# A change to a kernel

A Trainium2 kernel in raw Bass. Each change is traced through the code before it is run; then its result is given, and at the end why.

## The inputs

From the reference program:

~~~python
kernel_name = 'mk_sandwich_d1_jaxref_r4_7a4c79'
_drawn_inputs = setup_inputs
def setup_inputs(seed: int=0):
    np.random.seed(seed)
    _w = jnp.asarray
    def _L0_attn_setup():
        import jax, jax.numpy as jnp
        import numpy as np
        B, N, D = (8, 256, 256)
        H = 16
        HD = D // H
        key = jax.random.key(seed)
        ks = jax.random.split(key, 5)
        s = 0.02
        return {'x': jax.random.normal(ks[0], (B, N, D), dtype=jnp.float32), 'w_attn': jax.random.normal(ks[1], (D, 3 * D), dtype=jnp.float32) * s, 'b_attn': jnp.zeros((3 * D,), dtype=jnp.float32), 'w_proj': jax.random.normal(ks[2], (D, D), dtype=jnp.float32) * s, 'b_proj': jnp.zeros((D,), dtype=jnp.float32)}
    _L0_attn_in = _L0_attn_setup()
    def _L0_ffn_setup():
        import jax, jax.numpy as jnp
        import numpy as np
        D_IN, D_HID = (256, 1024)
        def _ternary(key, shape):
            return jax.random.randint(key, shape, -1, 2).astype(jnp.float32)
        def _tlin(x, w, s):
            return jnp.einsum('bsi,oi->bso', x, w) * s
        key = jax.random.key(seed)
        ks = jax.random.split(key, 12)
        inv = lambda fan: 1.0 / np.sqrt(fan).astype(np.float32)
        return {'x': jax.random.normal(ks[0], (4, 512, D_IN), dtype=jnp.float32), 'w1_w': _ternary(ks[1], (D_HID, D_IN)), 'w1_s': jax.random.uniform(ks[2], (D_HID,), dtype=jnp.float32) * inv(D_IN), 'w2_w': _ternary(ks[3], (D_HID, D_IN)), 'w2_s': jax.random.uniform(ks[4], (D_HID,), dtype=jnp.float32) * inv(D_IN), 'h1_w': _ternary(ks[5], (D_HID, D_HID)), 'h1_s': jax.random.uniform(ks[6], (D_HID,), dtype=jnp.float32) * inv(D_HID), 'h2_w': _ternary(ks[7], (D_HID, D_HID)), 'h2_s': jax.random.uniform(ks[8], (D_HID,), dtype=jnp.float32) * inv(D_HID), 'w3_w': _ternary(ks[9], (D_IN, D_HID)), 'w3_s': jax.random.uniform(ks[10], (D_IN,), dtype=jnp.float32) * inv(D_HID)}
    _L0_ffn_in = _L0_ffn_setup()
    _d = {'L0_attn_x': _L0_attn_in['x'], 'L0_attn_w_attn': _L0_attn_in['w_attn'], 'L0_attn_b_attn': _L0_attn_in['b_attn'], 'L0_attn_w_proj': _L0_attn_in['w_proj'], 'L0_attn_b_proj': _L0_attn_in['b_proj'], 'L0_ffn_w1_w': _L0_ffn_in['w1_w'], 'L0_ffn_w1_s': _L0_ffn_in['w1_s'], 'L0_ffn_w2_w': _L0_ffn_in['w2_w'], 'L0_ffn_w2_s': _L0_ffn_in['w2_s'], 'L0_ffn_h1_w': _L0_ffn_in['h1_w'], 'L0_ffn_h1_s': _L0_ffn_in['h1_s'], 'L0_ffn_h2_w': _L0_ffn_in['h2_w'], 'L0_ffn_h2_s': _L0_ffn_in['h2_s'], 'L0_ffn_w3_w': _L0_ffn_in['w3_w'], 'L0_ffn_w3_s': _L0_ffn_in['w3_s']}
    _x0 = _d['L0_attn_x']
    _d['L0_attn_x'] = jax.random.normal(jax.random.fold_in(jax.random.key(seed), 1), (1, 4096, 256), dtype=_x0.dtype)
    del _x0
    return _d
def setup_inputs(seed=0):
    import zlib
    import numpy as np
    out = dict(_drawn_inputs(seed))
    spreads = {'L0_attn_b_attn': (0.0, 0.1), 'L0_attn_b_proj': (0.0, 0.1)}
    factors = {}
    for name, (base, spread) in spreads.items():
        noise = np.random.default_rng([zlib.crc32(name.encode()), seed]).standard_normal(out[name].shape)
        drawn = base * np.exp(spread * noise) if base else spread * noise
        out[name] = jnp.asarray(drawn.astype(out[name].dtype))
    for name, factor in factors.items():
        out[name] = (out[name] * factor).astype(out[name].dtype)
    return out
~~~

## The kernel

This version passes the check below. Parts that the changes do not touch are left out, as marked.

~~~python
from contextlib import ExitStack
import concourse.bass as bass
from concourse import mybir
F32 = mybir.dt.float32
BF = mybir.dt.bfloat16
FR = mybir.dt.float32r
I32 = mybir.dt.int32
ALU = mybir.AluOpType
ACT = mybir.ActivationFunctionType
AX = mybir.AxisListType
T = 4096
D = 256
H = 16
HD = 16
F = 1024
CW = 512
NC = T // CW
GH = 4
NG = H // GH
SLOTS = 4
PBN = 8
LSTEP = 3
ORDERS = [[0, 1, 2, 3, 4, 5, 6, 7], [6, 0, 7, 1, 5, 2, 4, 3],
          [3, 4, 2, 5, 1, 7, 0, 6], [7, 6, 5, 4, 3, 2, 1, 0]]
RATE = 1.5
LEAD = 6.0
LEAD_END = 9.0
PIECE = 1.2
STB = [0, 1, 2]
MXB = [3, 5]
# ... lines 31 to 36 stand in the diff
QPART = [0, 1, 0]
ROWS = 48
UNITS = [(g, c) for g in range(NG) for c in ORDERS[g]]
NU = len(UNITS)
LENGTH = [4 * c + 4 for _, c in UNITS]
BEGIN = [sum(LENGTH[:u]) for u in range(NU + 1)]
# ... lines 43 to 48 stand in the diff
class Lane:
    def __init__(self, e):
        self.e = e
        self.seen = {}
    def wait_ge(self, sem, value):
        if self.seen.get(sem.name, 0) < value:
            self.e.wait_ge(sem, value)
            self.seen[sem.name] = value
def row_max_times():
    clock = [0.0]
    for u, (g, c) in enumerate(UNITS):
        for kt in range(LENGTH[u]):
            clock.append(clock[-1] + 0.1 + 1.6 * (1 - max(0, kt - 4 * c) / 4))
    def to_clock(t):
        i = min(max(int(t // 1), 0), len(clock) - 2)
        return clock[i] + (t - i) * (clock[i + 1] - clock[i])
    def to_step(v):
        i = sum(x <= v for x in clock[1:-1])
        return i + (v - clock[i]) / (clock[i + 1] - clock[i])
    due = []
    until = float("inf")
    for u in range(NU - 1, NC - 1, -1):
        until = min(until, to_clock(BEGIN[u]) - (LEAD_END if u >= NU - 5 else LEAD))
        low = to_clock(max(BEGIN[NC - 1] - MARGIN, BEGIN[u - 3] + 2))
        n = PIECES[u]
        start = max(until - (PIECE * n + 1.0) / RATE, low)
        due += [start + (until - start) * i / n for i in range(n - 1, -1, -1)]
        until = start
    due = [to_step(v) for v in due[::-1]]
    for i in range(1, len(due)):
        due[i] = max(due[i], due[i - 1])
    for u in range(NC - 1, -1, -1):
# ... lines 81 to 88 stand in the diff
    turns, loads, unloaded = [], [], []
    def advance(upto):
        nonlocal chunk, called, queued, at
        said = ""
        t = min(at, upto)
        while True:
            while chunk < NC:
                first = ends[chunk - 1] if chunk else -40
                per = 16 if chunk else 24
                if called >= per * (t - first) / (ends[chunk] - first) and t < ends[chunk]:
# ... lines 99 to 111 left out
    step = 0
# ... lines 113 to 115 left out
        for kt in range(LENGTH[u]):
# ... lines 117 to 129 left out
def inputs(turned, projected):
    yield from turned(0)
    for c in range(NC):
        ahead = turned(c + 1) if c + 1 < NC else iter(())
        for _ in projected(c):
            yield
            for _ in range(3):
                next(ahead, None)
        yield
def build(nc, x, w_attn, b_attn, b_qk, w_proj, b_proj, w1t, w1_s, w2t, w2_s, h1t, h1_s, h2t, h2_s,
          w3t, w3_s, ident, out):
    scr = nc.dram_tensor("qk_parts", (2, 2 * D, T), F32, kind="Internal").ap()
    mscr = nc.dram_tensor("row_max", (NG * NC, 2, GH * CW), F32, kind="Internal").ap()
# ... lines 143 to 150 left out
    with ctx:
        def sb(name, shape, dt=F32):
            return ctx.enter_context(nc.sbuf_tensor(name, shape, dt))
        def sem(name):
            return ctx.enter_context(nc.semaphore(name))
        base = -(-nc.sbuf_base // 32) * 32
        sb("area", [128, 18432 + 16384 + 8192 + 8704])
        def at(name, first, n, dt=F32):
# ... lines 159 to 161 left out
        ks = at("ks", A1, 16384, FR)
# ... lines 163 to 170 left out
        har = at("har", A2, 8192, FR)
        xtr = at("xtr", A3, 4096, FR)
        late3 = at("late3", A3 + 4352, 4352)
        wlr = at("wlr", A0 + 14336 + 3072, 1024, FR)
        acc = sb("acc", [128, 44])
        accs = sb("accs", [128, 1])
# ... lines 177 to 185 stand in the diff
        stats = sb("stats", [128, 4, 6])
        mv = sb("mv", [128, 4, 2])
        ve = sb("ve", [128, 4])
        rstd = sb("rstd", [128, 4])
        half = sb("half", [128, 4])
        mp = sb("mp", [128, 2, GH, 4, NC])
        mm = sb("mm", [128, 16])
        m1 = sb("m1", [16, 2, 128], FR)
        ps = ctx.enter_context(nc.psum_tensor("ps", [128, 8, 512], F32))
        KS = ks[:, :].rearrange("p (b h t) -> p b h t", b=2, h=2)
        QS = qs[:, :].rearrange("p (s h t) -> p s h t", s=SLOTS, h=2)
        PB = pb[:, :].rearrange("p (n t) -> p n t", n=PBN)
# ... lines 198 to 205 left out
        INT = [b[1] for b in bufs]
# ... lines 207 to 213 left out
        WP = tail[:, 0:512].rearrange("p (k n) -> p k n", k=2)
# ... lines 215 to 220 left out
        STG = [tail[:, 1024 + 512 * i:1536 + 512 * i] for i in range(2)]
        LO = wst[:, 0:512]
        HI = wst[:, 512:1024]
        XX = [late3[:, 1024 * b:1024 + 1024 * b].rearrange("p (i d) -> p i d", i=4)
              for b in range(2)]
        YY = late3[:, 2048:3072].rearrange("p (i d) -> p i d", i=4)
        OT = late3[:, 3072:4096].rearrange("p (k t) -> p k t", k=2)
# ... lines 228 to 234 left out
        HA = [har[:, 4096 * i:4096 * i + 4096].rearrange("p (k t) -> p k t", k=8) for i in range(2)]
# ... lines 236 to 239 left out
        s_c = sem("s_c")
        s_g = sem("s_g")
# ... lines 242 to 252 left out
        s_lo = sem("s_lo")
# ... lines 254 to 257 left out
        s_ql = [sem(f"s_q{s}") for s in range(SLOTS)]
        s_ap = sem("s_ap")
        s_mx = sem("s_mx")
        s_mt = sem("s_mt")
        s_ms = sem("s_ms")
        s_mw = [sem("s_mw0"), sem("s_mw1")]
# ... lines 264 to 269 stand in the diff
        s_wx = [sem("s_wx0"), sem("s_wx1")]
        s_wh = sem("s_wh")
        s_wb = sem("s_wb")
        s_wa = sem("s_wa")
        s_wd = sem("s_wd")
# ... lines 275 to 307 left out
        turns, q_loads = beats()
# ... lines 309 to 311 left out
        def st_done(u):
            return 4 * BEGIN[u + 1]
# ... lines 314 to 317 left out
        def split_tiles():
            n = 0
            for name, src, res in (("w1", w1t, W1), ("w2", w2t, W2), ("h1", h1t, H1),
                                   ("h2", h2t, None), ("w3", w3t, W3)):
                K, N = src.shape
                kk, nn = max(1, 512 // N), min(512, N)
                for k in range(0, K // 128, kk):
                    for j in range(0, N, nn):
                        yield n, name, src, res, kk, slice(k, k + kk), slice(j, j + nn)
                        n += 1
        def part(a, ks, js):
            return a.rearrange("(k p) n -> p k n", p=128)[:, ks, js]
# ... lines 330 to 336 stand in the diff
                r = taken % len(MXB)
                taken += 1
                bank_of[what] = ps[:, MXB[r]:MXB[r] + 2, :]
                w.wait_ge(*ring_free[r])
                return r, bank_of[what]
            def turned(c):
# ... lines 343 to 346 left out
                r, bank = take(("turn", c))
                for k in range(2):
                    for i in range(4):
                        mm_ = e.transpose(bank[:, k, 128 * i:128 * i + 128],
                                          INX[c % 2][:, i, 128 * k:128 * k + 128], idf[:, :])
                mm_.then_inc(s_tr, 1)
                ring_free[r] = (s_xt, c + 1)
                yield
            def projected(c):
                for kind, f in stages():
                    if kind == "qk":
# ... lines 358 to 361 left out
                        for k in range(2):
                            mm_ = e.matmul(bank[:, 0, :], wa[:, k, 128 * f:128 * f + 128],
                                           INT[c % 2][:, k, :], start=(k == 0), stop=(k == 1))
                        mm_.then_inc(s_qk, 1)
                    if kind == "v":
                        r, bank = take(("v", c, f))
                        ring_free[r] = (s_ve, 4 * c + f + 2)
                        for i in (f, f + 1):
                            for k in range(2):
                                mm_ = e.matmul(bank[:, i % 2, 0:D], INT[c % 2][:, k, 128 * i:128 * i + 128],
                                               wa[:, k, 2 * D:3 * D], start=(k == 0),
                                               stop=(k == 1))
                            mm_.then_inc(s_v, 1)
                    yield
            def pieces():
                n = 0
                for u, (g, c) in enumerate(UNITS):
                    for p in range(2):
                        for qt in range(4):
                            for k in range(c + 1):
                                wide = CW if k < c else 128 * (qt + 1)
                                w.wait_ge(s_ql[u % SLOTS], 96 * (u // SLOTS + 1))
                                w.wait_ge(s_kl[g], 96 * (k + 1))
                                r, bank = take(("piece", n))
                                for j in range(2):
                                    rows = slice(64 * j, 64 * j + ROWS)
                                    mm_ = e.matmul(
                                        bank[:, j, 0:wide],
                                        QS[rows, u % SLOTS, p, 128 * qt:128 * qt + 128],
# ... lines 391 to 410 stand in the diff
                yield
                for i in range(4):
                    w.wait_ge(s_on, 2 * n + 2)
                    w.wait_ge(s_wl, 96)
                    r, bank = take(("proj", n, i))
                    for k in range(2):
                        mm_ = e.matmul(bank[:, 0, 0:D], OT[:, k, 128 * i:128 * i + 128],
                                       WP[:, k, :], start=(k == 0), stop=(k == 1))
                    mm_.then_inc(s_pj, 1)
                    yield r, (s_y, 4 * n + i + 1)
            def values(step, u, kt):
# ... lines 422 to 427 stand in the diff
                    mm_ = e.matmul(ps[32 * h:32 * h + HD + 1, OUB, off:CW],
                                   V[:, kt, GH * g + h, :], PB[:, (4 * step + h) % PBN, off:CW],
                                   start=(kt == 0), stop=(kt == 4 * c + 3),
                                   tile_position=(0, 32 * h))
                mm_.then_inc(s_pv, 1)
            chunks, maxima = inputs(turned, projected), pieces()
            def beat(n):
                for kind in turns[n]:
                    next(chunks if kind == "c" else maxima)
            early = iter(())
            def early_front():
                for _ in range(12 + 14):
                    yield
                for said in front_a(0, take):
                    if said:
                        ring_free[said[0]] = said[1]
                    yield
            step = 0
            late = None
            for u, (g, c) in enumerate(UNITS):
                for kt in range(LENGTH[u]):
                    beat(3 * step)
                    off = 128 * max(0, kt - 4 * c)
                    for p in range(2):
                        w.wait_ge(s_mr[u % SLOTS], 32 * (u // SLOTS + 1))
                        w.wait_ge(s_ql[u % SLOTS], 96 * (u // SLOTS + 1))
                        w.wait_ge(s_kl[g], 96 * (kt // 4 + 1))
                        n = 4 * step + 2 * p
                        for j in range(2):
                            rows = slice(64 * j, 64 * j + ROWS + 2)
                            if n + j >= len(STB):
                                w.wait_ge(s_ex, n + j + 1 - len(STB))
# ... lines 460 to 474 stand in the diff
                    late = (step, u, kt)
                    step += 1
                    if u == NU - 4 and kt == 0:
                        w.wait_ge(s_fl, 1)
                        r, bank = take("flag")
                        e.matmul(bank[0:1, 0, 0:1], accs[:, :], one[:, :], start=True,
                                 stop=True).then_inc(s_fl, 1)
                        ring_free[r] = (s_fl, 3)
                        early = early_front()
                    next(early, None)
# ... lines 485 to 489 left out
            w.wait_ge(s_ex, NSC)
            w.wait_ge(s_oc, NU)
            for r in range(len(MXB)):
                w.wait_ge(*ring_free[r])
        def tensor_late(e, general):
# ... lines 495 to 498 left out
            def take(what):
                nonlocal taken
                r = taken % 8
                taken += 1
                bank_of[what] = ps[:, r, :]
                if free8[r]:
                    w.wait_ge(*free8[r])
                return r, bank_of[what]
# ... lines 507 to 510 left out
            def front_b(n):
                for k in range(2):
                    w.wait_ge(s_yr, 4 * n + 4)
                    r, bank = take(("back", n, k))
                    for i in range(4):
                        mm_ = e.transpose(bank[:, 128 * i:128 * i + 128],
                                          YY[:, i, 128 * k:128 * k + 128], idf[:, :])
                    mm_.then_inc(s_t3, 1)
                    free8[r] = (s_c4, 2 * n + k + 1)
            def front_a(n):
                yield
                yield
                for i in range(4):
                    w.wait_ge(s_on, 2 * n + 2)
                    r, bank = take(("proj", n, i))
                    for k in range(2):
                        mm_ = e.matmul(bank[:, 0:D], OT[:, k, 128 * i:128 * i + 128], WP[:, k, :],
                                       start=(k == 0), stop=(k == 1))
                    mm_.then_inc(s_pj, 1)
                    free8[r] = (s_y, 4 * n + i + 1)
                    yield
            def product(what, W, m, src, nk, ready):
# ... lines 533 to 536 left out
                for k in range(nk):
                    w.wait_ge(*ready(k))
                    e.matmul(bank, W[:, k, ms], src[0][:, k, :], start=(k == 0), stop=False)
                    if general:
                        w.wait_ge(s_wr, 16 * lows_used)
                        mm_ = e.matmul(bank, rest[:, k, :], src[0][:, k, :], start=False,
                                       stop=False)
                        if k == nk - 1:
                            mm_.then_inc(s_wf, 1)
                    mm_ = e.matmul(bank, W[:, k, ms], src[1][:, k, :], start=False,
                                   stop=(k == nk - 1))
                mm_.then_inc(s_mm, 1)
# ... lines 549 to 551 left out
            for n in range(NC):
# ... lines 553 to 575 left out
                for i in range(4):
                    r, bank = take(("w3", n, i))
                    isl = slice(128 * i, 128 * i + 128)
                    for k in range(8):
# ... lines 580 to 584 left out
                        if general:
                            w.wait_ge(s_wr, 16 * lows_used)
                            mm_ = e.matmul(bank[:, 0:D], HA[0][:, k, isl], rest[:, k % 4, :],
                                           start=False, stop=False)
                            if k % 4 == 3:
                                mm_.then_inc(s_wf, 1)
                        mm_ = e.matmul(bank[:, 0:D], HA[1][:, k, isl], W3[:, k, :], start=False,
                                       stop=(k == 7))
                    mm_.then_inc(s_l4, 1)
                    free8[r] = (s_z, 4 * n + i + 1)
        def vector_program(e):
            w = Lane(e)
            norms = 0
            def norm_steps(tiles):
# ... lines 599 to 606 left out
                    e.bn_aggr(mv[:, i, :], stats[:, i, :]).then_inc(s_ag, 1)
                yield
                w.wait_ge(s_ag, 4 * n + 4)
                e.tensor_scalar(ve[:, :], mv[:, :, 0:2].rearrange("p i c -> p c i")[:, 1, :], EPS,
                                None, ALU.add).then_inc(s_vv, 1)
                yield
# ... lines 613 to 621 stand in the diff
                yield from norm_steps([X[:, i, :] for i in range(4)])
                yield
                for i in range(4):
                    w.wait_ge(s_pw, norms)
                    e.tensor_scalar(X[:, i, :], X[:, i, :], mv[:, i, 0:1], rstd[:, i:i + 1],
                                    ALU.subtract, ALU.mult).then_inc(s_xn, 1)
                    yield
                yield
            def projected(c):
                b = c % 2
                for kind, f in stages():
                    if kind == "v":
# ... lines 634 to 640 stand in the diff
                                bv.rearrange("p (h d) -> p h d", h=H), ALU.add).then_inc(s_ve, 1)
                    yield
            def pieces():
                n = 0
                for u, (g, c) in enumerate(UNITS):
                    for p in range(2):
                        for qt in range(4):
                            for k in range(c + 1):
                                wide = CW if k < c else 128 * (qt + 1)
                                w.wait_ge(s_ap, n + 1)
                                e.tensor_reduce(mp[:, u % 2, 2 * p:2 * p + 2, qt, k],
                                                bank_of["piece", n][:, :, 0:wide], AX.X,
# ... lines 653 to 667 stand in the diff
                e.tensor_scalar(m1[:, 0, :], bank[0:16, 0, 0:128], -1.0, None,
                                ALU.mult).then_inc(s_ms, 1)
                w.wait_ge(s_ms, 3 * u + 2)
                e.scalar_tensor_tensor(out=m1[:, 1, :], in0=bank[0:16, 0, 0:128], scalar=-1.0,
                                       in1=m1[:, 0, :].bitcast(F32), op0=ALU.mult,
                                       op1=ALU.subtract).then_inc(s_ms, 1)
            def front_a(n):
                b = n % 2
                X = XX[b]
# ... lines 677 to 694 left out
                for i in range(4):
                    w.wait_ge(s_pw, norms)
                    e.tensor_scalar(YY[:, i, :], YY[:, i, :], mv[:, i, 0:1], rstd[:, i:i + 1],
                                    ALU.subtract, ALU.mult).then_inc(s_yn, 1)
                    yield
                for i in range(4):
                    w.wait_ge(s_yn, 4 * n + 4)
                    e.tensor_tensor(X[:, i, :], X[:, i, :], YY[:, i, :], ALU.add).then_inc(s_res, 1)
# ... lines 703 to 705 left out
                for i in range(4):
                    w.wait_ge(s_pw, norms)
                    e.tensor_scalar(YY[:, i, :], X[:, i, :], mv[:, i, 0:1], rstd[:, i:i + 1],
                                    ALU.subtract, ALU.mult).then_inc(s_yr, 1)
# ... lines 710 to 714 left out
            def early_front():
                for _ in range(12):
                    yield
                reciprocal(0)
                for _ in range(14):
                    yield
                yield from front_a(0)
            chunks, maxima = inputs(turned, projected), pieces()
# ... lines 723 to 725 left out
            early = iter(())
            step = 0
            for u in range(NU):
                for kt in range(LENGTH[u]):
# ... lines 730 to 732 left out
                    if u == NU - 4 and kt == 0:
                        w.wait_ge(s_wa, NS)
                        e.tensor_reduce(accs[:, :], acc[:, :], AX.X, ALU.add).then_inc(s_fl, 1)
# ... lines 736 to 743 left out
            def two_parts(bank, dst, n, j, m):
                w.wait_ge(s_sp, 24 * n + j + 1)
                e.tensor_tensor(dst[1][:, m, :], bank, dst[0][:, m, :],
                                ALU.subtract).then_inc(s_sq, 1)
            def front_b(n):
                b = n % 2
                for k in range(2):
                    w.wait_ge(s_c3, 2 * n + k + 1)
                    e.tensor_tensor(XT[b][1][:, k, :], bank_of["back", n, k], XT[b][0][:, k, :],
                                    ALU.subtract).then_inc(s_c4, 1)
# ... lines 754 to 817 left out
        def scalar_program(e):
# ... lines 819 to 846 left out
            def split():
                for n, name, src, res, kk, ks, js in split_tiles():
                    flat = lambda a: a.rearrange("p (k n) -> p k n", k=kk)
                    yield
                    w.wait_ge(s_wx[n % 2], 16 * (n // 2 + 1))
                    w.wait_ge(s_scr[0], 128)
                    w.wait_ge(s_scr[1], 128)
                    w.wait_ge(s_v, 32)
                    if res is None and n > H2_TILES[0]:
                        w.wait_ge(s_we, 16 * (n - H2_TILES[0]))
                    e.copy(flat(HI) if res is None else res[:, ks, js],
                           flat(STG[n % 2])).then_inc(s_wh, 1)
                    yield
                    yield
                    w.wait_ge(s_wb, n + 1)
                    e.activation(STG[n % 2], LO, ACT.Abs,
                                 accum_out=acc[:, n:n + 1]).then_inc(s_wa, 1)
                    yield
# ... lines 865 to 867 left out
            chunks, maxima, weights = inputs(turned, projected), maxima_none(), split()
# ... lines 869 to 871 left out
            step = 0
            for u, (g, c) in enumerate(UNITS):
                for kt in range(LENGTH[u]):
                    off = 128 * max(0, kt - 4 * c)
                    beat(3 * step)
                    for p in range(2):
                        for h in (2 * p, 2 * p + 1):
                            n = 4 * step + h
                            w.wait_ge(s_sT, n + 1)
                            if step >= 2:
                                w.wait_ge(s_pv, step - 1)
                            e.activation(PB[:, n % PBN, off:CW], ps[:, STB[n % len(STB)], off:CW],
                                         ACT.Exp, scale=HD ** -0.5).then_inc(s_ex, 1)
# ... lines 885 to 905 left out
            for n in range(NC):
# ... lines 907 to 932 left out
                    two_parts(bank, HA, n, 16 + m, m)
                if n + 1 < NC:
                    front_b(n + 1)
        def gpsimd_program(e):
            w = Lane(e)
# ... lines 938 to 958 stand in the diff
                root(c)
# ... lines 960 to 974 stand in the diff
                        w.wait_ge(s_hi, 4 * c + f + 1)
                        if c or f:
                            w.wait_ge(s_lo, 4 * c + f)
                        low = TP[c % 2][:, 1, f, :]
# ... lines 979 to 997 stand in the diff
            def dma(dst, src):
                dst, src = (a.bitcast(F32) if a.dtype == FR else a for a in (dst, src))
                return e.dma_start(dst, src)
            dma(idf[:, :], ident).then_inc(s_id, 16)
            dma(wa, w_attn.rearrange("(k p) n -> p k n", p=128)).then_inc(s_w, 16)
            dma(ba[:, :], b_qk).then_inc(s_w, 16)
            dma(bv, b_attn[2 * D:3 * D].rearrange("(a n) -> a n", a=1)
                .to_broadcast([128, D])).then_inc(s_w, 16)
            def load_x(c):
                if c >= 2:
                    w.wait_ge(s_tr, c - 1)
                dma(INX[c % 2], x[c * CW:(c + 1) * CW, :].rearrange(
                    "(i p) d -> p i d", p=128)).then_inc(s_x[c % 2], 16)
# ... lines 1011 to 1017 stand in the diff
                    w.wait_ge(s_sT, st_done(NC * (g - 1) - 1))
                for j in range(2):
                    for i in range(3):
                        first = 64 * j + 16 * i
                        dma(KS[first:first + 16, g % 2, :, c * CW:(c + 1) * CW],
                            scr[KPART[i], D + 64 * g:D + 64 * g + 64, c * CW:(c + 1) * CW]
                            .rearrange("(h j d) t -> j d h t", j=2, d=HD)[j]).then_inc(s_kl[g], 16)
            def load_q(u):
                g, c = UNITS[u]
                w.wait_ge(s_scr[c % 2], 32 * (c // 2 + 1))
                if u >= SLOTS:
                    w.wait_ge(s_sT, st_done(u - SLOTS))
                for j in range(2):
                    for i in range(3):
                        first = 64 * j + 16 * i
# ... lines 1033 to 1036 left out
            def turned(c):
# ... lines 1038 to 1041 left out
            def projected(c):
                for kind, f in stages():
                    yield
                w.wait_ge(s_lo, 4 * c + 4)
                for i in range(2):
                    dma(scr[i].rearrange("(f p) t -> p f t", p=128)[:, :, c * CW:(c + 1) * CW],
# ... lines 1048 to 1050 left out
                for n in range(c - 2, c + 1 if c == NC - 1 else c - 1):
                    if n >= 0:
                        load_k(1, n)
            def pieces():
                n = 0
# ... lines 1056 to 1072 stand in the diff
                g, c = UNITS[u]
                w.wait_ge(s_oc, u + 1)
                for h in range(GH):
                    dma(oscr[16 * (GH * g + h):16 * (GH * g + h) + 16, c * CW:(c + 1) * CW],
                        OB[32 * h:32 * h + 16, u % 2, :]).then_inc(s_os[u % 2], 16)
                    dma(dscr[c, GH * g + h:GH * g + h + 1, :],
                        OB[32 * h + 16:32 * h + 17, u % 2, :]).then_inc(s_os[u % 2], 16)
            def split():
                w.wait_ge(s_scr[0], 128)
                w.wait_ge(s_scr[1], 128)
                w.wait_ge(s_tr, 8)
                w.wait_ge(s_v, 32)
                dma(WP, w_proj.rearrange("(k p) n -> p k n", p=128)).then_inc(s_wl, 16)
                for dst, src in ((S1, w1_s), (S2, w2_s), (G1, h1_s), (G2, h2_s)):
                    dma(dst, src).then_inc(s_wl, 16)
                dma(S3, w3_s.rearrange("(a n) -> a n", a=1).to_broadcast(
                    [128, D])).then_inc(s_wl, 16)
                for n, name, src, res, kk, ks, js in split_tiles():
                    flat = lambda a: a.rearrange("p (k n) -> p k n", k=kk)
                    if n >= 2:
                        w.wait_ge(s_wa, n - 1)
                    dma(flat(STG[n % 2]), part(src, ks, js)).then_inc(s_wx[n % 2], 16)
                    yield
                    yield
                    w.wait_ge(s_wb, n + 1)
                    dma(part(lows[name], ks, js), flat(LO)).then_inc(s_wd, 16)
                    if res is None:
                        w.wait_ge(s_wh, n + 1)
                        dma(part(h2hi, ks, js), flat(HI)).then_inc(s_we, 16)
                    yield
                    yield
            def load_den(n):
# ... lines 1105 to 1107 left out
                dma(RD[b], dscr[c].rearrange("h (j t) -> (h j) t", t=64)).then_inc(s_dn[b], 16)
            def store_rec(n):
                b, c = n % 2, ORDER[n]
                w.wait_ge(s_rc, n + 1)
                dma(rscr[c].rearrange("h (j t) -> (h j) t", t=64), RD[b]).then_inc(s_rs[b], 16)
            def load_rec(n, dn):
                b, c = n % 2, ORDER[n]
                w.wait_ge(s_rs[b], 16 * (n // 2 + 1))
                for k in range(2):
                    for h in range(8):
                        dma(dn[16 * h:16 * h + 16, k, :], rscr[c, 8 * k + h:8 * k + h + 1, :]
                            .to_broadcast([16, CW])).then_inc(s_dr[b], 16)
            def load_in(n):
# ... lines 1121 to 1127 left out
                dma(OT, oscr.rearrange("(k p) t -> p k t", p=128)[
                    :, :, c * CW:(c + 1) * CW]).then_inc(s_in[b], 16)
# ... lines 1130 to 1135 left out
            def v_free():
                w.wait_ge(s_sT, st_done(NU - 5))
                w.wait_ge(s_pv, BEGIN[NU - 4])
            def early_front():
                load_den(0)
                for _ in range(12):
                    yield
                store_rec(0)
                v_free()
                load_rec(0, DN0)
                load_in(0)
                for _ in range(14):
                    yield
# ... lines 1149 to 1192 left out
            def dma(dst, src):
                dst, src = (a.bitcast(F32) if a.dtype == FR else a for a in (dst, src))
                return e.dma_start(dst, src)
# ... lines 1196 to 1323 left out
~~~

## The check

Each version is built for the chip and then run in the instruction-level simulator with its race detector on. The run must end, and the outputs must be finite and agree with the reference within bounds. A version can fail by a data race, a semaphore race, a deadlock, NaN or inf, wrong values, a read of memory that it has not written, or a refusal by the build. The simulator fills memory that was never written with NaN and refuses most reads of bytes that still belong to an earlier tile.

## Change 1, to the kernel above

~~~diff
--- before.py
+++ after.py
@@ -31,6 +31,8 @@
 OUB = 7
 PAHEAD = 4
 MARGIN = 3
+TURN = 2
+TURN_LEAD = 3.5
 NEG = -1.0e30
 EPS = 1e-5
 KPART = [0, 0, 1]
@@ -43,6 +45,7 @@
 STEPS = BEGIN[NU]
 PIECES = [2 * GH * (c + 1) for _, c in UNITS]
 PBEGIN = [sum(PIECES[:u]) for u in range(NU + 1)]
+MASKED = [2 * sum(k >= 4 * c for _, c in UNITS[:u] for k in range(4 * c + 4)) for u in range(NU)]
 ORDER = list(range(NC - 1, -1, -1))
 AHEAD_CALLS, CHUNK_CALLS = 13, 7
 SPLIT_FROM = 84
@@ -81,8 +84,19 @@
         n = LENGTH[u]
         due = [BEGIN[u] - n - MARGIN + i / 2 for i in range(2 * n)] + due
     return due
+DUE = row_max_times()
+def rows_at():
+    found = {}
+    for u in range(NU):
+        n = PBEGIN[u + 1]
+        while (u >= NC and n < min(PBEGIN[u + 1] + TURN, PBEGIN[NU])
+               and DUE[n] < BEGIN[u] - TURN_LEAD):
+            n += 1
+        found[n] = u
+    return found
+ROWS_AT = rows_at()
 def beats():
-    due = row_max_times()
+    due = DUE
     ends = [-15, -10] + [2 * c * c - 2 * c - 7 - PAHEAD for c in range(2, NC)]
     chunk = called = queued = 0
     at = -40
@@ -177,9 +191,9 @@
         one = sb("one", [128, 1])
         flag = sb("flag", [1, 1])
         idf = sb("idf", [128, 128])
-        idb = sb("idb", [128, 128], BF)
-        mask_k = sb("mask_k", [128, 128], BF)
-        mask_q = sb("mask_q", [128, 128], BF)
+        pick_a = sb("pick_a", [128, 128], BF)
+        pick_b = sb("pick_b", [128, 128], BF)
+        tri = sb("tri", [128, 64], BF)
         wa = r4[:, 14336:15872].rearrange("p (k n) -> p k n", k=2)
         ba = sb("ba", [128, 4])
         bv = r4[:, 15872:16128]
@@ -264,6 +278,7 @@
         s_mr = [sem(f"s_mr{s}") for s in range(SLOTS)]
         s_sT = sem("s_sT")
         s_ex = sem("s_ex")
+        s_pm = sem("s_pm")
         s_pv = sem("s_pv")
         s_oc = sem("s_oc")
         s_os = [sem("s_os0"), sem("s_os1")]
@@ -330,7 +345,7 @@
         bank_of = {}
         def tensor_program(e):
             w = Lane(e)
-            ring_free = [(s_c, 4)] * len(MXB)
+            ring_free = [(s_c, 5)] * len(MXB)
             taken = 0
             def take(what):
                 nonlocal taken
@@ -391,20 +406,25 @@
                                         KS[rows, g % 2, p, CW * k:CW * k + wide], start=True,
                                         stop=k < c, tile_position=(64 * j, 0))
                                 if k == c:
-                                    w.wait_ge(s_c, 3)
-                                    w.wait_ge(s_g, 2)
-                                    for j in range(2):
-                                        mm_ = e.matmul(bank[:, j, wide - 128:wide], idb[:, :],
-                                                       mask_q[:, :], start=False, stop=True)
+                                    w.wait_ge(s_c, 11)
+                                    w.wait_ge(s_g, 5)
+                                    for pick, first in ((pick_a, wide - 128), (pick_b, wide - 64)):
+                                        for j in range(2):
+                                            rows = slice(64 * j, 64 * j + 64)
+                                            mm_ = e.matmul(
+                                                bank[:, j, first:first + 64], pick[rows, :],
+                                                tri[rows, :], start=False, stop=pick is pick_b,
+                                                tile_position=(64 * j, 0))
                                 mm_.then_inc(s_ap, 1)
                                 n += 1
                                 ring_free[r] = (s_mx, n)
-                                if n == PBEGIN[u + 1]:
-                                    r, bank = take(("rows", u))
-                                    w.wait_ge(s_ms, 3 * u + 1)
+                                if n in ROWS_AT:
+                                    v = ROWS_AT[n]
+                                    r, bank = take(("rows", v))
+                                    w.wait_ge(s_ms, 3 * v + 1)
                                     e.transpose(bank[0:16, 0, 0:128], mm[:, :],
                                                 idf[:, :]).then_inc(s_mt, 1)
-                                    ring_free[r] = (s_ms, 3 * u + 3)
+                                    ring_free[r] = (s_ms, 3 * v + 3)
                                 yield
             def front_a(n, take):
                 yield
@@ -422,6 +442,8 @@
                 g, c = UNITS[u]
                 off = 128 * max(0, kt - 4 * c)
                 w.wait_ge(s_ex, 4 * step + 4)
+                if kt >= 4 * c:
+                    w.wait_ge(s_pm, MASKED[u] + 2 * (kt - 4 * c) + 2)
                 w.wait_ge(s_oc, u)
                 w.wait_ge(s_ve, 4 * (kt // 4) + 4)
                 for h in range(GH):
@@ -460,15 +482,8 @@
                             mm_ = e.matmul(ps[:, STB[(n + j) % len(STB)], off:CW],
                                            KS[rows, g % 2, p, 128 * kt:128 * kt + 128],
                                            QS[rows, u % SLOTS, p, off:CW], start=True,
-                                           stop=kt < 4 * c, tile_position=(64 * j, 0))
-                            if kt < 4 * c:
-                                mm_.then_inc(s_sT, 1)
-                        if kt >= 4 * c:
-                            w.wait_ge(s_c, 3)
-                            w.wait_ge(s_g, 4)
-                            for j in range(2):
-                                e.matmul(ps[:, STB[(n + j) % len(STB)], off:off + 128], idb[:, :],
-                                         mask_k[:, :], start=False, stop=True).then_inc(s_sT, 1)
+                                           stop=True, tile_position=(64 * j, 0))
+                            mm_.then_inc(s_sT, 1)
                         beat(3 * step + p + 1)
                     if late is not None:
                         values(*late)
@@ -613,9 +628,17 @@
                 yield
             e.memset(half[:, :], -0.5).then_inc(s_c, 1)
             e.memset(one[:, :], 1.0).then_inc(s_c, 1)
+            e.memset(pick_a[:, :], 0.0).then_inc(s_c, 1)
+            e.memset(pick_b[:, :], 0.0).then_inc(s_c, 1)
+            e.memset(ps[:, OUB, :], 0.0).then_inc(s_c, 1)
             w.wait_ge(s_id, 16)
-            e.tensor_copy(idb[:, :], idf[:, :]).then_inc(s_c, 1)
-            e.memset(ps[:, OUB, :], 0.0).then_inc(s_c, 1)
+            w.wait_ge(s_c, 4)
+            for f in (0, 64):
+                rows = slice(f, f + 64)
+                e.tensor_copy(pick_a[rows, 0:63], idf[rows, f:f + 63]).then_inc(s_c, 1)
+                e.tensor_copy(pick_b[rows, 0:64], idf[rows, f + 63:f + 64].to_broadcast(
+                    [64, 64])).then_inc(s_c, 1)
+                e.tensor_copy(pick_b[rows, 64:127], idf[rows, f:f + 63]).then_inc(s_c, 1)
             def turned(c):
                 X = INX[c % 2]
                 w.wait_ge(s_x[c % 2], 16 * (c // 2 + 1))
@@ -634,7 +657,7 @@
                         for i in (f, f + 1):
                             w.wait_ge(s_v, 4 * c + i + 1)
                             w.wait_ge(s_w, 48)
-                            w.wait_ge(s_g, 7)
+                            w.wait_ge(s_g, 8)
                             e.tensor_tensor(
                                 V[:, 4 * c + i, :, 0:HD],
                                 bank_of["v", c, f][:, i % 2, 0:D].rearrange("p (h d) -> p h d", h=H),
@@ -653,15 +676,16 @@
                                                 ALU.max).then_inc(s_mx, 1)
                                 n += 1
                                 if n == PBEGIN[u + 1]:
-                                    row_max(u, c, n)
+                                    w.wait_ge(s_mx, n)
+                                    if u:
+                                        w.wait_ge(s_mt, u)
+                                    e.tensor_reduce(mm[:, :], mp[:, u % 2, :, :, 0:c + 1], AX.X,
+                                                    ALU.max).then_inc(s_ms, 1)
+                                if n in ROWS_AT:
+                                    row_max(ROWS_AT[n])
                                 yield
-            def row_max(u, c, n):
+            def row_max(u):
                 bank = bank_of["rows", u]
-                w.wait_ge(s_mx, n)
-                if u:
-                    w.wait_ge(s_mt, u)
-                e.tensor_reduce(mm[:, :], mp[:, u % 2, :, :, 0:c + 1], AX.X,
-                                ALU.max).then_inc(s_ms, 1)
                 w.wait_ge(s_mt, u + 1)
                 if u:
                     w.wait_ge(s_mw[(u - 1) % 2], 16 * ((u - 1) // 2 + 1))
@@ -938,21 +962,25 @@
             def root(n):
                 w.wait_ge(s_vv, n + 1)
                 e.tensor_tensor(rstd[:, :], ve[:, :], half[:, :], ALU.pow).then_inc(s_pw, 1)
-            e.memset(mask_q[:, :], 0.0).then_inc(s_g, 1)
+            halves = (slice(0, 64), slice(64, 128))
+            e.memset(tri[:, :], 0.0).then_inc(s_g, 1)
             w.wait_ge(s_g, 1)
-            e.affine_select(out=mask_q[:, :], in_=mask_q[:, :], compare_op=ALU.is_ge, fill=NEG,
-                            base=0, pattern=[[-1, 128]], channel_multiplier=1).then_inc(s_g, 1)
-            e.memset(mask_k[:, :], 0.0).then_inc(s_g, 1)
+            for rows in halves:
+                e.affine_select(out=tri[rows, :], in_=tri[rows, :], compare_op=ALU.is_ge,
+                                fill=NEG, base=0, pattern=[[-1, 64]],
+                                channel_multiplier=1).then_inc(s_g, 1)
             w.wait_ge(s_g, 3)
-            e.affine_select(out=mask_k[:, :], in_=mask_k[:, :], compare_op=ALU.is_ge, fill=NEG,
-                            base=0, pattern=[[1, 128]], channel_multiplier=-1).then_inc(s_g, 1)
+            for rows in halves:
+                e.affine_select(out=tri[rows, :], in_=tri[rows, :], compare_op=ALU.is_ge,
+                                fill=NEG, base=62, pattern=[[0, 64]],
+                                channel_multiplier=-1).then_inc(s_g, 1)
             for n, rows in enumerate((slice(32, 64), slice(96, 128))):
-                w.wait_ge(s_g, 4 + n)
+                w.wait_ge(s_g, 5 + n)
                 e.memset(KS[rows, 0, :, 0:CW].bitcast(F32), 1.0).then_inc(s_g, 1)
-            w.wait_ge(s_g, 6)
+            w.wait_ge(s_g, 7)
             e.memset(V[:, :, :, HD:HD + 1], 1.0).then_inc(s_g, 1)
             w.wait_ge(s_c, 1)
-            w.wait_ge(s_g, 7)
+            w.wait_ge(s_g, 8)
             def turned(c):
                 for _ in range(6):
                     yield
@@ -960,15 +988,17 @@
                 w.wait_ge(s_pw, c + 1)
                 if c == 0:
                     for n, rows in enumerate((slice(32, 64), slice(96, 128))):
-                        w.wait_ge(s_g, 7 + n)
+                        w.wait_ge(s_g, 8 + n)
                         e.memset(KS[rows, 0, :, CW:T].bitcast(F32), 1.0).then_inc(s_g, 1)
-                    w.wait_ge(s_g, 9)
+                    w.wait_ge(s_g, 10)
                 if c == 1:
                     for n, rows in enumerate((slice(32, 64), slice(96, 128))):
                         if n:
                             w.wait_ge(s_ko, n)
                         e.memset(KS[rows, 1, :, :].bitcast(F32), 1.0).then_inc(s_ko, 1)
                     w.wait_ge(s_ko, 2)
+                for _ in range(7):
+                    yield
             def projected(c):
                 for kind, f in stages():
                     if kind == "qk":
@@ -979,19 +1009,60 @@
                         e.tensor_tensor(low, low.bitcast(F32), TP[c % 2][:, 0, f, :].bitcast(F32),
                                         ALU.subtract).then_inc(s_lo, 1)
                     yield
-            for _ in inputs(turned, projected):
+            def split():
+                for n, name, src, res, kk, ks, js in split_tiles():
+                    flat = lambda a: a.rearrange("p (k n) -> p k n", k=kk)
+                    yield
+                    yield
+                    w.wait_ge(s_wh, n + 1)
+                    if n:
+                        w.wait_ge(s_wd, 16 * n)
+                        w.wait_ge(s_wa, n)
+                    e.tensor_tensor(flat(LO), flat(STG[n % 2]),
+                                    flat(HI) if res is None else res[:, ks, js],
+                                    ALU.subtract).then_inc(s_wb, 1)
+                    yield
+                    yield
+            def early_front():
+                for _ in range(12 + 14 + 2 + 4 + 6):
+                    yield
+                root(NC)
+                for _ in range(1 + 4 + 4 + 6):
+                    yield
+                root(NC + 1)
+            def masks(u, step, kt, p):
+                n = MASKED[u] + 2 * (kt - 4 * UNITS[u][1]) + p
+                off = 128 * (kt - 4 * UNITS[u][1])
+                first = (4 * step + 2 * p) % PBN
+                a = PB[:, first:first + 2, off:off + 128]
+                w.wait_ge(s_ex, 4 * step + 2 * p + 2)
+                if n:
+                    w.wait_ge(s_pm, n)
+                e.affine_select(out=a, in_=a, compare_op=ALU.is_ge, fill=0.0, base=0,
+                                pattern=[[0, 2], [1, 128]], channel_multiplier=-1).then_inc(s_pm, 1)
+            chunks, weights, early = inputs(turned, projected), split(), iter(())
+            step = 0
+            for u, (g, c) in enumerate(UNITS):
+                for kt in range(LENGTH[u]):
+                    for j in range(3):
+                        for kind in turns[3 * step + j]:
+                            if kind == "c":
+                                next(chunks)
+                        if j and kt >= 4 * c:
+                            masks(u, step, kt, j - 1)
+                    step += 1
+                    if step > SPLIT_FROM and step % 2:
+                        next(weights, None)
+                    if u == NU - 4 and kt == 0:
+                        for _ in weights:
+                            pass
+                        early = early_front()
+                    next(early, None)
+                    if u > NU - 4:
+                        next(early, None)
+            for _ in early:
                 pass
-            w.wait_ge(s_lo, 4 * NC)
-            for n, name, src, res, kk, ks, js in split_tiles():
-                flat = lambda a: a.rearrange("p (k n) -> p k n", k=kk)
-                w.wait_ge(s_wh, n + 1)
-                if n:
-                    w.wait_ge(s_wd, 16 * n)
-                    w.wait_ge(s_wa, n)
-                e.tensor_tensor(flat(LO), flat(STG[n % 2]),
-                                flat(HI) if res is None else res[:, ks, js],
-                                ALU.subtract).then_inc(s_wb, 1)
-            for n in range(NC, 4 * NC):
+            for n in range(NC + 2, 4 * NC):
                 root(n)
         def sync_program(e):
             w = Lane(e)
@@ -1011,7 +1082,7 @@
             def load_k(g, c):
                 w.wait_ge(s_scr[c % 2], 32 * (c // 2 + 1))
                 if g == 0:
-                    w.wait_ge(s_g, 9 if c else 6)
+                    w.wait_ge(s_g, 10 if c else 7)
                 if g == 1:
                     w.wait_ge(s_ko, 2)
                 if g >= 2:
@@ -1056,17 +1127,18 @@
                 for u, (g, c) in enumerate(UNITS):
                     for _ in range(PIECES[u]):
                         n += 1
-                        if n == PBEGIN[u + 1]:
-                            s = u % SLOTS
-                            w.wait_ge(s_ms, 3 * u + 3)
-                            dma(mscr[u].rearrange("i (p q) -> p i q", q=128),
-                                m1[:, :, :]).then_inc(s_mw[u % 2], 16)
-                            w.wait_ge(s_mw[u % 2], 16 * (u // 2 + 1))
-                            if u >= SLOTS:
-                                w.wait_ge(s_sT, st_done(u - SLOTS))
+                        if n in ROWS_AT:
+                            v = ROWS_AT[n]
+                            s = v % SLOTS
+                            w.wait_ge(s_ms, 3 * v + 3)
+                            dma(mscr[v].rearrange("i (p q) -> p i q", q=128),
+                                m1[:, :, :]).then_inc(s_mw[v % 2], 16)
+                            w.wait_ge(s_mw[v % 2], 16 * (v // 2 + 1))
+                            if v >= SLOTS:
+                                w.wait_ge(s_sT, st_done(v - SLOTS))
                             for j in range(2):
                                 dma(QS[64 * j + ROWS:64 * j + ROWS + 2, s, :, :],
-                                    mscr[u].rearrange("i (h j t) -> j i h t", j=2, t=CW)[j]
+                                    mscr[v].rearrange("i (h j t) -> j i h t", j=2, t=CW)[j]
                                     ).then_inc(s_mr[s], 16)
                         yield
             def flush(u):
~~~

### Trace

1. Hunks in order.
 - TURN, TURN_LEAD, MASKED, DUE and ROWS_AT are new. All but MASKED serve to move the row-max turn of a unit by up to 2 pieces.
 - idb, mask_k and mask_q become pick_a, pick_b `[128,128]` and tri `[128,64]`, all bf16. SBUF use shrinks.
 - s_pm is new. The first ring wait becomes `(s_c, 5)`.
 - The piece mask becomes four K=64 matmuls in the MXB banks.
 - Rows turns use `ROWS_AT[n]` in tensor, vector and sync.
 - values() waits on s_pm. The score mask matmuls go, and each score matmul increments s_sT.
 - Vector setup makes the picks. s_g targets shift (7→8, 9→10, 6→7).
 - gpsimd builds tri, then runs chunks, weight split, early roots and new `masks` on PB, step by step.

2. s_c counts: half 1, one 2, pick_a 3, pick_b 4, bank OUB 5, then 2×3 copies reach 11. The copies wait on `s_c, 4`, so both memsets precede them. Tensor waits on 11 before reading a pick and on 5 before the ring. Only vector is shown incrementing s_c, and its FIFO keeps the values unambiguous.

3. s_g counts: memset 1, two selects 2–3, two more 4–5, KS ones 6–7, V ones 8, KS rest 9–10. Tensor waits 5 for tri, vector waits 8 for V, load_k waits 7 or 10. Every consumer matches, and the second pair of selects waits on 3.

4. Does the split mask compute the causal mask? Let r be the row within a 64-half.
 - After the first select, tri[r,n] is NEG for n > r. The second keeps 62 − r ≥ 0, so row 63 becomes all NEG.
 - pick_a column m < 63 selects row m. Column 63 and columns 64..127 are zero. Block `wide-128` gets NEG where n > m. Row 63 needs none.
 - pick_b columns 0..63 select row 63, so all NEG. Columns 64..126 select row m−64, and column 127 is zero. Block `wide-64` is right too.
 - This needs the affine channel index to start at zero for rows 64..127. The Trainium skill does not say. The design depends on that in both selects, and it is the usual meaning of a sliced operand.

5. PSUM for those matmuls: half j writes only `bank[:, j]`, at tile_position (64j, 0), the row tile of the scores already in that bank. The skill's PSUM page warns about different row tiles in one bank; here j=0 and j=1 have different banks. `start=False` adds where the first matmul set the bits. Stop on pick_b leaves the pick_a columns without a stop, but before the change columns 0..wide−128 were read that way too, and last_mm has no effect on hardware by that page. The last matmul carries s_ap, and matmuls complete in order.

6. The bank-7 memset now precedes `w.wait_ge(s_id, 16)`, so `s_c >= 5` no longer implies that idf is loaded. Could tensor's transpose in turned read idf too early? Its waits (lines 343–346) are left out. It transposes normalised INX, which needs vector's s_xn. Vector issues that after its own s_id wait, so the order is transitive if that necessary wait is there.

7. PB masks. For step s, pair p: slots first=(4s+2p)%8 and first+1, never wrapping. `pattern=[[0,2],[1,128]]`, multiplier −1 keeps query ≥ key, where partition is the key; fill 0. Columns off..off+127 are exactly what mask_k covered. Later columns need no mask.
 - The read waits for s_ex ≥ 4s+2p+2, so both exps are done.
 - MASKED[u] = 8u. For kt=4c, p gives n=8u, 8u+1, and values waits 8u+2. For kt=4c+3 it waits 8u+8. The last unit ends at 256 and matches.
 - Scalar rewrites a slot at step s+2 after s_pv ≥ s+1, i.e. after values(s), which waited on s_pm. WAR is closed by `w.wait_ge(s_pv, step - 1)`.
 - PB is in SBUF, so gpsimd may touch it.

8. Can exp of unmasked future scores overflow? The row max covers only causal keys. q and k entries have deviation about 16·0.02=0.32, so a score deviates about 0.4, scaled by 0.25. The exponents stay small, and the select replaces them with 0.

9. ROWS_AT. Units below 8 stay at PBEGIN[u+1]. Later ones shift at most 2, while the smallest unit has 8 pieces, so keys are unique and turns ordered. The last unit is capped at PBEGIN[NU].
 - mm for u is written at PBEGIN[u+1] after `wait_ge(s_mt, u)`, and rows(u−1) precedes it in all three programs. s_ms thus runs 3u+1, 3u+2, 3u+3 without mixing.
 - Next-unit pieces use mp[(u+1)%2], so the delay does not disturb mp.
 - A shift is made only while `DUE[n] < BEGIN[u] - TURN_LEAD`, so the turn is due over three steps before its scores. The queueing inside beats is partly left out.
 - Sync uses v for mscr, slot, s_mr and s_mw consistently.

10. Does the interleaved gpsimd run deadlock? Its turned has 6 + 7 = 13 yields, equal to AHEAD_CALLS. Projected has six stages plus one, equal to CHUNK_CALLS 7, taking four qk and two v stages. So `next(chunks)` does not run dry.
 - At step s gpsimd has done chunk calls of beats 3s, 3s+1 before waiting on exp(s,0). Scalar needs tensor's score(s,0), after beat 3s only. The same holds for p=1.
 - values(s) runs after tensor's step s+1 scores, and masks(s) come before gpsimd's beat 3(s+1). No cycle appears.

11. Split. Scalar copies HI in call 4n+2, gpsimd subtracts in 4n+3, scalar takes Abs in 4n+4, sync stores LO in 4n+3. s_wd 16n and s_wa n come from earlier calls. Tiles: 4+4+16+16+4=44, 176 calls; odd steps 85..535 give 226 calls before step index 536. The removed `s_lo, 4*NC` wait is covered: s_wh follows scalar's s_scr waits of 128.

12. Early roots: gpsimd call 39, then 54; 16+2·24=64 calls exist. Vector's s_vv ops are near calls 38–39 and 53–55 by the visible yields. Even if vector is one call later, it needs only masks up to the current step, already issued. The tail roots start at NC+2, so all 32 occur once.

13. Weighing: no race, count mismatch or cycle follows from the printed lines. The riskiest new access is gpsimd's in-place select on PB between exp and PV, closed by the s_ex wait and by `MASKED[u] + 2 * (kt - 4 * c) + 2`. Residual doubt lies in the left-out beat scheduling and in the affine base on rows 64..127. The forecast is a pass.

Verdict before the run: it passes the check (chance of passing: 82 in 100).

### Result

The version passed the check. It also gave the right result on a Trainium2 chip.

## Why change 1 passed

A near version deadlocked:

~~~text
DeadlockException: Deadlock detected!
simulate(): machine quiescent with 7 timeline(s) still parked — deadlock:
  Core 0: PE waits for SP, SP waits for DVE, DVE waits for PE.
  The program has branches, so an instruction said to be still to come may never run.
  Core 0: PE is stuck at I-9360 (EventSemaphore, just before kernel.py:471): s_mr0 (Sem135) is 192 and must be >= 224. SP I-21990 (DMACopy, kernel.py:1060) would add 16, but comes 1 instruction after I-21988, where SP is stuck; 3 more instructions would add to it.
[cut]
~~~

From that version to this one:

~~~diff
--- before.py
+++ after.py
@@ -33,4 +33,5 @@
 MARGIN = 3
 TURN = 2
+TURN_LEAD = 3.5
 NEG = -1.0e30
 EPS = 1e-5
@@ -45,5 +46,4 @@
 PIECES = [2 * GH * (c + 1) for _, c in UNITS]
 PBEGIN = [sum(PIECES[:u]) for u in range(NU + 1)]
-ROWS_AT = {PBEGIN[u + 1] + (TURN if NC <= u < NU - 1 else 0): u for u in range(NU)}
 MASKED = [2 * sum(k >= 4 * c for _, c in UNITS[:u] for k in range(4 * c + 4)) for u in range(NU)]
 ORDER = list(range(NC - 1, -1, -1))
@@ -85,6 +85,17 @@
         due = [BEGIN[u] - n - MARGIN + i / 2 for i in range(2 * n)] + due
     return due
+DUE = row_max_times()
+def rows_at():
+    found = {}
+    for u in range(NU):
+        n = PBEGIN[u + 1]
+        while (u >= NC and n < min(PBEGIN[u + 1] + TURN, PBEGIN[NU])
+               and DUE[n] < BEGIN[u] - TURN_LEAD):
+            n += 1
+        found[n] = u
+    return found
+ROWS_AT = rows_at()
 def beats():
-    due = row_max_times()
+    due = DUE
     ends = [-15, -10] + [2 * c * c - 2 * c - 7 - PAHEAD for c in range(2, NC)]
     chunk = called = queued = 0
~~~

The easiest break is moving a unit's "rows" turn past the scores that need it. Tensor's scores wait on `s_mr[u % SLOTS]`. That wait is met by sync's DMAs, which need vector's `s_ms`, and vector needs tensor's transpose. All of these turns are keyed by `ROWS_AT`, so the transpose must precede those scores on tensor's own queue. That rule comes from the code.

The near version always shifted by `TURN` from `NC <= u < NU - 1`. Its message shows s_mr0 at 192, needing 224. With `32 * (u // SLOTS + 1)` and slot 0, that is u = 24, and the cycle is PE, SP, DVE, PE.

Recounting `row_max_times`, unit 24 (c = 7) spans 52.0 clock units. Unit 25's 56 pieces therefore start at 52 − 6 − 68.2/1.5 ≈ 0.53 after `BEGIN[24]` = 432, or step 432.3. A turn two pieces into unit 25 lies behind tensor's wait at step 432.

The new loop shifts only while `DUE[n] < BEGIN[u] - TURN_LEAD`, here 428.5. Unit 24 therefore keeps its turn at `PBEGIN[25]`, with its own last piece, which `LEAD` makes due more than 6 clock units before `BEGIN[24]`.

The trace in hindsight. The forecast was right. Step 9 decided it: it quoted `DUE[n] < BEGIN[u] - TURN_LEAD` and drew the lead from it. It ran no unit by hand, however, and did not examine an unshifted turn such as unit 24's. Step 13 ranked the PB select as riskiest, while the near version's run shows the turn placement was the fragile part.

The recounts agree: 44 tiles and 176 calls against 226, 64 early calls, `MASKED[u]` = 8u, s_c 11, s_g 10.

Steps 6, 9, 10 and 12 leaned partly on left-out lines, and step 4 on a guess about the affine base of rows 64..127. The passing check and the right result on the chip settle those doubts for this version.

To carry over. When a turn that feeds a later wait on the same engine is postponed by a fixed number of scheduled pieces, compute when those extra pieces are due for every unit that is shifted, and check that they come before that wait.
